# A change to a kernel

A Trainium2 kernel in raw Bass. Each change is traced through the code before it is run; then its result is given, and at the end why.

## The inputs

From the reference program:

~~~python
kernel_name = 'mk_lm_tower_d1_tok_ids1024_r4_3bb9a3'
~~~

The reference program's inputs, by name, type and shape:

~~~text
x: int32 [8, 256]
L0_tok_emb: float32 [7500, 256]
L0_tok_attn_w: float32 [4, 4, 256, 256]
L0_tok_attn_b: float32 [4, 4, 256]
L0_tok_ln_a: float32 [4, 2, 256]
L0_tok_ln_b: float32 [4, 2, 256]
L0_tok_w1: float32 [4, 256, 1024]
L0_tok_b1: float32 [4, 1024]
L0_tok_w2: float32 [4, 1024, 256]
L0_tok_b2: float32 [4, 256]
L0_tok_norm_a: float32 [256]
L0_tok_norm_b: float32 [256]
L0_attn_gamma: float32 [256]
L0_attn_w_qkv: float32 [256, 3072]
L0_attn_w_out: float32 [1024, 256]
L0_attn_pm_k: float32 [16, 16, 64]
L0_attn_pm_v: float32 [16, 16, 64]
L0_ffn_gate_w: float32 [256, 16]
L0_ffn_gate_b: float32 [16]
L0_ffn_ew1: float32 [16, 256, 512]
L0_ffn_ew3: float32 [16, 256, 512]
L0_ffn_ew2: float32 [16, 512, 256]
L0_ffn_sw1: float32 [2, 256, 512]
L0_ffn_sw3: float32 [2, 256, 512]
L0_ffn_sw2: float32 [2, 512, 256]
~~~

## The kernel

This version passes the check below. Parts that the changes do not touch are left out, as marked.

~~~python
import concourse.bass as bass
from concourse import mybir
from contextlib import ExitStack
import numpy as np
F32 = mybir.dt.float32
I32 = mybir.dt.int32
U32 = mybir.dt.uint32
ALU = mybir.AluOpType
ACT = mybir.ActivationFunctionType
AX = mybir.AxisListType
P = 128
B, S, D = 8, 256, 256
NT = S // P
KD = D // P
PAIRS = B // 2
# ... lines 16 to 24 left out
E, TOPK, HID, SHARED = 16, 2, 512, 2
N = B * S
CAP = -(-(N * TOPK * 5) // (E * 4))
# ... lines 28 to 32 left out
class Tally:
    def __init__(self, sem, per, credit=0):
        self.sem, self.per, self.credit = sem, per, credit
# ... lines 36 to 38 left out
    def up(self, ins, by=1):
        ins.then_inc(self.sem, by)
        self.n += by
    def wait(self, eng, n=None, t=None):
        base = self.base if t is None else t * self.per
        eng.wait_ge(self.sem, base + self.credit + (self.n if n is None else n))
    def whole(self):
        assert self.n == self.per, (self.sem, self.n, self.per)
def embed_and_encoder(nc, io, h, wqkv, wout, s_w2):
    ctx = ExitStack()
    with ctx:
        sb = lambda name, shape, dt=F32: ctx.enter_context(nc.sbuf_tensor(name, shape, dt))
        pb = lambda name, shape: ctx.enter_context(nc.psum_tensor(name, shape, F32))
        sem = lambda name: ctx.enter_context(nc.semaphore(name))
# ... lines 53 to 56 left out
        w1 = [w[:, 2048:4096].rearrange("p (k n) -> p k n", k=KD) for w in weights]
# ... lines 58 to 61 left out
        idx = sb("idx", [P, B * NT], I32)
        idxf = sb("idxf", [P, B * NT])
        idxn = sb("idxn", [P, B * NT])
        idxu = sb("idxu", [P, B * NT], U32)
        pe_sb = sb("pe_sb", [P, NT, D])
# ... lines 67 to 73 left out
        yT = [sb(f"yT{a}", [P, KD, S]) for a in range(2)]
# ... lines 75 to 88 left out
        order, ring = [], [0]
        def use(u, b=None):
            if b is None:
                b = ring[0] % 4
                ring[0] += 1
            order.append((u, b))
# ... lines 95 to 97 left out
        use((0, "yT", 0), 5)
        use((1, "yT", 0), 6)
        use((0, "q", 0)), use((0, "k", 0)), use((0, "v", 0), 4)
        use_group(0)
        use((1, "q", 0), 5), use((1, "k", 0), 6), use((1, "v", 0), 7)
        for g in range(1, 9):
            if g < 8:
                use_group(g)
            if g == 5:
# ... lines 107 to 116 stand in the diff
            if g == 7:
                use((0, "y2T", 0), 6)
        use((1, "rT", 0))
        for i in range(1, 4):
            use((0, "w1", i))
        use((1, "wo", 0))
        use((0, "w2", 0), 4)
        use((1, "y2T", 0), 7)
        for i in range(4):
            use((1, "w1", i))
        use((1, "w2", 0), 7)
        place = {u: (b, sum(c == b for _, c in order[:n])) for n, (u, b) in enumerate(order)}
# ... lines 129 to 135 stand in the diff
        s_free = [sem(f"s_free{i}") for i in range(8)]
        NLOAD = 3
        FIRST = 4 + 2 + B + 2 * 5
        names = dict(yn1_ready=2, yn2_ready=2, max_ready=32, rb_ready=2,
                     var1_ready=2, var2_ready=2, sd1_ready=2, sd2_ready=2, dve_step=26)
        sems = {n: sem(n) for n in names}
        def tallies():
            return {n: Tally(sems[n], per) for n, per in names.items()}
        def acquire(pe, t, u):
            b, use = place[u]
            pe.wait_ge(s_free[b], t * USES[b] + use + 1)
            return bank[b]
        def filled(ins, u):
            ins.then_inc(s_full[place[u][0]], 1)
        def take(eng, t, u):
            b, use = place[u]
            eng.wait_ge(s_full[b], t * USES[b] + use + 1)
            return bank[b]
        def release(ins, u):
            ins.then_inc(s_free[place[u][0]], 1)
# ... lines 156 to 165 left out
        def _(sp):
            sp.dma_start(idx[:], io["idx"]).then_inc(s_idx, 16)
            sp.dma_start(pe_sb[:], io["pe"]).then_inc(s_const, 16)
            sp.dma_start(ident[:], io["ident"]).then_inc(s_const, 16)
            sp.dma_start(qmask[:], io["qmask"]).then_inc(s_const, 16)
            for l in range(L):
                if l >= 2:
                    sp.wait_ge(sems["dve_step"], FIRST + names["dve_step"] * (l - 1) * PAIRS)
# ... lines 174 to 176 left out
            sp.dma_start(wqkv[:], io["wqkv"]).then_inc(s_w2, 16)
            sp.dma_start(wout[:], io["wout"]).then_inc(s_w2, 16)
        @block.gpsimd
        def _(pool):
            nc.gpsimd.memset(half[:], 0.5).then_inc(sems["sd1_ready"], 1)
# ... lines 182 to 188 stand in the diff
                nc.gpsimd.tensor_tensor(sd[a][:], mv[a][:, :, 1], half[:], ALU.pow).then_inc(sems[f"sd{k}_ready"], 1)
            for a in range(2):
                root(tallies(), 1, a, 0)
            for l2, lp, p, t in turns(pool):
                for k, turn in ((1, t + 1), (2, t)):
# ... lines 194 to 196 left out
        def _(pe):
            pe.wait_ge(s_const, 48)
            def transposed(t, u, src, T, ready, n):
                g = acquire(pe, t, u)
                T[ready].wait(pe, n, t)
# ... lines 202 to 206 left out
            for a in range(2):
                transposed(0, (a, "yT", 0), yn1[a], tallies(), "yn1_ready", a + 1)
            for l2, lp, p, t in turns(pe):
# ... lines 210 to 213 left out
                def feature_major(a, name, w):
                    g = acquire(pe, t, (a, name, 0))
                    for m in range(KD):
                        for k in range(KD):
                            last = pe.matmul(g[:, m * S:(m + 1) * S], w[:, k, m * P:(m + 1) * P],
                                             yT[a][:, k, :], start=(k == 0), stop=(k == KD - 1))
                    filled(last, (a, name, 0))
                def token_major(a, name, src, w, kt):
                    g = acquire(pe, t, (a, name, 0))
# ... lines 223 to 227 left out
                def scores(grp):
# ... lines 229 to 235 left out
                    for odd in range(2):
                        for j in range(4):
                            if not odd:
                                gs.append(acquire(pe, t, units[j]))
# ... lines 240 to 245 left out
                def turn_probs(u):
                    a, i = divmod(u, 16)
                    g = acquire(pe, t, (a, "pt", i))
# ... lines 249 to 253 left out
                def pv(u):
                    a, i = divmod(u, 16)
                    if i == 0:
                        acquire(pe, t, (a, "o", 0))
# ... lines 258 to 267 left out
                def ffn_up(a, i):
                    evacuated(pe, t, (a, "y2T", 0))
                    g = acquire(pe, t, (a, "w1", i))
                    for m in range(2):
                        f = 2 * i + m
                        for k in range(KD):
                            last = pe.matmul(g[:, m * S:(m + 1) * S], w1[lp][:, k, f * P:(f + 1) * P],
                                             yT[a][:, k, :], start=(k == 0), stop=(k == KD - 1))
                    filled(last, (a, "w1", i))
                def ffn_down(a):
                    g = acquire(pe, t, (a, "w2", 0))
                    for i in range(NT):
                        for f in range(FT):
                            if i == 0 and f % 2 == 0:
                                evacuated(pe, t, (a, "w1", f // 2))
# ... lines 283 to 285 left out
                def qkv(a):
                    evacuated(pe, t, (a, "yT", 0))
                    feature_major(a, "q", wq)
                    feature_major(a, "k", wk)
                    token_major(a, "v", yT[a], wv, KD)
# ... lines 291 to 297 left out
                scores(0)
                qkv(1)
                for grp in range(1, 9):
                    if grp < 8:
                        scores(grp)
                    if grp == 5:
# ... lines 304 to 313 stand in the diff
                    if grp == 7:
                        transposed(t, (0, "y2T", 0), yn2[0], T, "yn2_ready", 1)
                pv(30)
                pv(31)
                r_T(1)
                for i in range(1, 4):
                    ffn_up(0, i)
                project_out(1)
                ffn_down(0)
                transposed(t, (1, "y2T", 0), yn2[1], T, "yn2_ready", 2)
                for a in range(2):
                    transposed(t + 1, (a, "yT", 0), yn1[a], T, "yn1_ready", a + 1)
                for i in range(4):
                    ffn_up(1, i)
                ffn_down(1)
        @block.scalar
        def _(act):
            for l2, lp, p, t in turns(act):
# ... lines 332 to 334 left out
                def y_out(a, name, ln):
                    u = (a, name, 0)
                    g = take(act, t, u)
                    for k in range(KD):
                        last = nc.scalar.activation(yT[a][:, k, :], g[:, k * S:(k + 1) * S], ACT.Identity,
                                                    scale=cols[lp][:, C_LNA + 2 * ln + k:C_LNA + 2 * ln + k + 1],
                                                    bias=cols[lp][:, C_LNB + 2 * ln + k:C_LNB + 2 * ln + k + 1])
                    release(last, u)
                def exps(u):
                    a, i = divmod(u, 16)
                    un = (a, "S", i)
                    T["max_ready"].wait(act, u + 1)
# ... lines 347 to 352 left out
                    release(last, un)
                def copy_pt(u):
                    un = (u // 16, "pt", u % 16)
                    g = take(act, t, un)
                    release(nc.scalar.activation(pts[u % 4][:], g[:].rearrange("p (x k s) -> p x k s", x=2, k=NT), ACT.Copy), un)
                def r_out(a):
                    u = (a, "rT", 0)
                    g = take(act, t, u)
                    release(nc.scalar.activation(rT[a][:], g[:], ACT.Copy), u)
                def relu(a, i):
                    u = (a, "w1", i)
                    g = take(act, t, u)
# ... lines 365 to 368 left out
                    release(last, u)
                def k_out(a):
                    u = (a, "k", 0)
                    g = take(act, t, u)
# ... lines 373 to 375 left out
                    release(last, u)
                act.wait_ge(s_w[lp], l2 * (16 * NLOAD) + 16 * NLOAD)
                y_out(0, "yT", 0)
                y_out(1, "yT", 0)
                k_out(0)
                for j in range(4):
                    exps(j)
                k_out(1)
                for grp in range(1, 9):
                    for j in range(4):
                        if grp < 8:
# ... lines 387 to 396 stand in the diff
                y_out(1, "y2T", 1)
                relu(1, 1)
                relu(1, 3)
        @block.vector
        def _(dve):
# ... lines 402 to 404 left out
            step = sems["dve_step"]
            nc.vector.tensor_copy(idxf[:], idx[:]).then_inc(step, 1)
            dve.wait_ge(step, 1)
            nc.vector.tensor_scalar(idxn[:], idxf[:], 0.0, float(V), ALU.is_lt, ALU.mult).then_inc(step, 1)
            dve.wait_ge(step, 2)
            nc.vector.tensor_tensor(idxf[:], idxf[:], idxn[:], ALU.add).then_inc(step, 1)
            dve.wait_ge(step, 3)
            nc.vector.tensor_scalar(idxn[:], idxf[:], 0.0, float(V - 1), ALU.max, ALU.min).then_inc(step, 1)
            dve.wait_ge(step, 4)
            nc.vector.tensor_copy(idxu[:], idxn[:]).then_inc(s_idx, 1)
# ... lines 415 to 425 stand in the diff
                chain.wait(dve)
                chain.up(nc.vector.memset(scratch[:, 8:], 0.0))
            def stats_of(chain, k, a, seq):
                after_held(chain)
                for i in range(NT):
                    last = nc.vector.bn_stats(stats[a][:, i, :], h[:, seq, i, :])
                chain.up(last)
# ... lines 433 to 436 left out
            def normalise(chain, T, k, a, seq, t):
                T[f"sd{k}_ready"].credit = 2 - k
                T[f"sd{k}_ready"].wait(dve, a + 1, t)
                chain.up(nc.vector.tensor_scalar(den[a][:], sd[a][:], float((D / (D - 1)) ** 0.5), TOK_EPS, ALU.mult, ALU.add))
                chain.wait(dve)
                chain.up(nc.vector.reciprocal(rstd[a][:], den[a][:]))
                chain.wait(dve)
                for i in range(NT):
                    last = nc.vector.tensor_scalar((yn1, yn2)[k - 1][a][:, i, :], h[:, seq, i, :], mv[a][:, i, 0:1],
                                                   rstd[a][:, i:i + 1], ALU.subtract, ALU.mult)
                last.then_inc(sems[f"yn{k}_ready"], 1)
            for a in range(2):
# ... lines 449 to 454 stand in the diff
                for x in T.values():
                    x.turn(t)
                T["dve_step"].credit = FIRST
                chain = T["dve_step"]
                ahead = lambda a: ((p + 1) & (PAIRS - 1)) * 2 + a
                def q_out(a):
                    u = (a, "q", 0)
                    g = take(dve, t, u)
                    for x in range(STRIP):
                        for m in range(KD):
                            last = nc.vector.tensor_scalar(qm[a][:, x, m, :], g[:, m * S:(m + 1) * S],
                                                           cols[lp][:, C_BQ + m:C_BQ + m + 1], qmask[:, x:x + 1],
                                                           ALU.add, ALU.mult)
                    release(last, u)
                def v_out(a):
                    u = (a, "v", 0)
                    g = take(dve, t, u)
                    gv = g[:].rearrange("p (i n x d) -> p i n x d", i=NT, x=2, d=DK)
                    bv = rows[lp][:, R_BV, :].rearrange("p (n x d) -> p n x d", x=2, d=DK)
                    for i in range(NT):
                        for x in range(2):
                            last = nc.vector.tensor_tensor(v[a][:, i, :, x, x * DK:(x + 1) * DK], gv[:, i, :, x, :],
                                                           bv[:, :, x, :], ALU.add)
                    release(last, u)
                def row_max(u):
                    a, i = divmod(u, 16)
                    g = take(dve, t, (a, "S", i))
# ... lines 482 to 485 left out
                def copy_pt(u):
                    un = (u // 16, "pt", u % 16)
                    g = take(dve, t, un)
                    release(nc.vector.tensor_copy(pts[u % 4][:], g[:].rearrange("p (x k s) -> p x k s", x=2, k=NT)), un)
                def recips(a):
                    evacuated(dve, t, (a, "S", 15))
                    chain.up(nc.vector.reciprocal(rinv[a][:], rsum[a][:]))
                    chain.wait(dve)
                    nc.vector.tensor_copy(rb[a][:], rinv[a][:].rearrange("p (i n x) -> p i n x", i=NT, x=1)
                                          .to_broadcast((P, NT, H, DK))).then_inc(sems["rb_ready"], 1)
                def o_norm(a):
                    evacuated(dve, t, (a, "rT", 0))
                    g = take(dve, t, (a, "o", 0))
                    release(nc.vector.tensor_tensor(oT[a][:].rearrange("p k s -> p (k s)"), g[:],
                                                    rT[a][:].rearrange("p k s -> p (k s)"), ALU.mult), (a, "o", 0))
                def residual(a, name, row):
                    u = (a, name, 0)
                    g = take(dve, t, u)
                    ins = nc.vector.tensor_tensor(h[:, 2 * p + a], h[:, 2 * p + a], g[:].rearrange("p (i d) -> p i d", i=NT), ALU.add)
                    release(ins, u)
                    evacuated(dve, t, u)
                    return nc.vector.tensor_tensor(h[:, 2 * p + a], h[:, 2 * p + a],
                                                   rows[lp][:, row:row + 1, :].to_broadcast((P, NT, D)), ALU.add)
                def relu(a, i):
                    u = (a, "w1", i)
                    g = take(dve, t, u)
                    for m in range(2):
                        f = 2 * i + m
                        last = nc.vector.tensor_scalar(aT[a][:, f, :], g[:, m * S:(m + 1) * S],
                                                       cols[lp][:, C_B1 + f:C_B1 + f + 1], 0.0, ALU.add, ALU.max)
                    release(last, u)
                def residual_add(a, name, row):
                    chain.up(residual(a, name, row))
# ... lines 519 to 557 left out
def windowed_attention(nc, io, h, wqkv, wout, s_w2):
    ctx = ExitStack()
    with ctx:
        sb = lambda name, shape, dt=F32: ctx.enter_context(nc.sbuf_tensor(name, shape, dt))
        pb = lambda name, shape: ctx.enter_context(nc.psum_tensor(name, shape, F32))
        sem = lambda name: ctx.enter_context(nc.semaphore(name))
# ... lines 564 to 578 left out
        yT = [sb(f"w_yT{a}", [P, KD, S]) for a in range(2)]
# ... lines 580 to 590 left out
        scratch = sb("w_scratch", [P, 17])
        bank = [pb(f"w_bank{i}", [P, 512]) for i in range(8)]
        NEXT = 1
        second = [(1, n, i, 0) for n in "qkv" for i in range(4)]
        first = [(0, n, i, NEXT) for n in "qkv" for i in range(4)]
        between = {(0, 3): second[:3]}
# ... lines 597 to 607 stand in the diff
        def use(u, b=None):
            if b is None:
                b = ring[0] % 4
                ring[0] += 1
            order.append((u, b))
        for g in range(9):
# ... lines 614 to 618 left out
            for j in range(4):
# ... lines 620 to 624 left out
                for *u, _ in between.get((g, j), ()):
# ... lines 626 to 630 left out
        ahead_units = [tuple(u[:3]) for key in sorted(between) for u in between[key] if u[3]]
# ... lines 632 to 645 left out
        s_const = sem("w_const")
        s_full = [sem(f"w_full{i}") for i in range(8)]
        s_free = [sem(f"w_free{i}") for i in range(8)]
        NORM = 2 * 13
        names = dict(yn_ready=2, max_ready=32, rb_ready=8, var_ready=4, sd_ready=4, dve_step=40 + NORM)
        sems = {n: sem("w_" + n) for n in names}
        FIRST = 1 + NORM
# ... lines 653 to 658 left out
        def acquire(pe, t, u):
            b, use = place[u]
            pe.wait_ge(s_free[b], base(u, t) + use + 1)
            return bank[b]
        def filled(ins, u):
            ins.then_inc(s_full[place[u][0]], signals(u))
        def take(eng, t, u):
            b, use = place[u]
            eng.wait_ge(s_full[b], base(u, t) + use + 1)
            return bank[b]
        def release(ins, u):
            ins.then_inc(s_free[place[u][0]], signals(u))
# ... lines 671 to 686 left out
        @block.gpsimd
        def _(pool):
            nc.gpsimd.memset(expo[:, 0, :], 0.5).then_inc(sems["sd_ready"], 1)
            nc.gpsimd.memset(expo[:, 1, :], -0.5).then_inc(sems["sd_ready"], 1)
            pool.wait_ge(sems["sd_ready"], 2)
# ... lines 692 to 700 stand in the diff
                    ins.then_inc(sems["sd_ready"], 1)
        @block.tensor
        def _(pe):
            pe.wait_ge(s_const, 16 * NCONST)
            pe.wait_ge(s_w2, 32)
            def project(u, t):
# ... lines 707 to 709 left out
                if n == "yT":
                    g = acquire(pe, t, u)
                    tallies(t)["yn_ready"].wait(pe, 1 + a)
# ... lines 713 to 717 left out
                if n == "q" and i == 0:
                    evacuated(pe, t, (a, "yT", 0))
                g = acquire(pe, t, u)
                if n in "qk":
                    for x in range(2):
                        m = "qk".index(n) * CT + 2 * i + x
                        for k in range(KD):
                            last = pe.matmul(g[:, x * S:(x + 1) * S], wqkv[:, k, m * P:(m + 1) * P],
                                             yT[a][:, k, :], start=(k == 0), stop=(k == KD - 1))
                else:
                    w, half = divmod(i, 2)
                    for k in range(KD):
                        last = pe.matmul(g[:], yT[a][:, k, w * P:(w + 1) * P],
# ... lines 731 to 733 left out
            def project_out(a, t):
                u = (a, "wo", 0)
                g = acquire(pe, t, u)
# ... lines 737 to 745 left out
            for t, final in turns(pe):
                T = tallies(t)
                def scores(grp):
                    a, w = grp // 4, (grp % 4) // 2
                    units = [(a, "S", 4 * (grp % 4) + j) for j in range(4)]
                    gs = [acquire(pe, t, u) for u in units] if grp % 4 == 0 else []
                    for x in range(2):
                        for j in range(4):
                            if not x and grp % 4:
                                gs.append(acquire(pe, t, units[j]))
# ... lines 756 to 761 left out
                def turn_probs(u):
                    a, i = divmod(u, 16)
                    g = acquire(pe, t, (a, "pt", i))[:].rearrange("p (x k s) -> p x k s", x=2, k=2)
# ... lines 765 to 769 left out
                def pv(u):
                    a, i = divmod(u, 16)
                    grp = u // 4
                    if u % 4 == 0:
                        acquire(pe, t, (a, "o", i // 4))
# ... lines 775 to 786 left out
                def r_T(grp):
                    u = (grp // 4, "rT", grp % 4)
                    g = acquire(pe, t, u)
                    T["rb_ready"].wait(pe, grp + 1)
# ... lines 791 to 797 left out
                for grp in range(9):
# ... lines 799 to 802 left out
                    for j in range(4):
# ... lines 804 to 808 left out
                        fill(between.get((grp, j), ()))
# ... lines 810 to 815 left out
        def _(act):
            act.wait_ge(s_const, 16 * NCONST)
            def evacuate(u, t):
                a, n, i = u
                if n == "yT":
                    g = take(act, t, u)
                    for k in range(KD):
                        last = nc.scalar.activation(yT[a][:, k, :], g[:, k * S:(k + 1) * S], ACT.Copy, scale=gamma[:, k:k + 1])
                    release(last, u)
                if n == "q":
                    g = take(act, t, u)
                    release(nc.scalar.activation(qT[a][:, 2 * i:2 * i + 2, :], g[:].rearrange("p (x s) -> p x s", x=2),
                                                 ACT.Copy, scale=float(DH2 ** -0.5)), u)
                if n == "v" and i % 2 == 0:
                    g = take(act, t, u)
                    release(nc.scalar.activation(v[a][:, i // 2, 0:512], g[:], ACT.Copy), u)
            for u in ahead_units:
                evacuate(u, 0)
            for t, final in turns(act):
# ... lines 835 to 839 left out
                def exps(u):
                    a, i = divmod(u, 16)
                    un = (a, "S", i)
                    T["max_ready"].wait(act, u + 1)
# ... lines 844 to 849 left out
                    release(last, un)
                def copy_pt(u):
                    un = (u // 16, "pt", u % 16)
                    g = take(act, t, un)[:].rearrange("p (x k s) -> p x k s", x=2, k=2)
                    nc.scalar.activation(pts[u % 4][0:PM, :, 1, :], g[0:PM, :, 1, :], ACT.Copy)
                    release(nc.scalar.activation(pts[u % 4][:, :, 0, :], g[:, :, 0, :], ACT.Copy), un)
                def r_out(grp):
                    u = (grp // 4, "rT", grp % 4)
                    g = take(act, t, u)
                    release(nc.scalar.activation(rT[grp % 2][:], g[:].rearrange("p (m s) -> p m s", m=4), ACT.Copy), u)
                for grp in range(9):
# ... lines 861 to 865 left out
                    for j in range(4):
                        if grp >= 1 and j % 2:
                            copy_pt(4 * (grp - 1) + j)
                        fill(between.get((grp, j), ()))
# ... lines 870 to 872 left out
        def _(dve):
# ... lines 874 to 882 left out
            def after_held(chain):
                chain.wait(dve)
                chain.up(nc.vector.memset(scratch[:, 8:9], 0.0))
            def stats_of(chain, a, s, mvs):
                after_held(chain)
                for i in range(NT):
                    last = nc.vector.bn_stats(stats[a][:, i, :], h[:, s, i, :])
                chain.up(last)
                after_held(chain)
                for i in range(NT):
# ... lines 893 to 899 stand in the diff
                chain.wait(dve)
                for i in range(NT):
                    last = nc.vector.tensor_scalar(h[:, s, i, :], h[:, s, i, :], mv[a][:, i, 0:1],
                                                   rstd[a][:, i:i + 1], ALU.subtract, ALU.mult)
                chain.up(last)
            def affine(chain, s):
                chain.wait(dve)
                chain.up(nc.vector.tensor_tensor(h[:, s], h[:, s], normab[:, 0:1, :].to_broadcast((P, NT, D)), ALU.mult))
                chain.wait(dve)
                chain.up(nc.vector.tensor_tensor(h[:, s], h[:, s], normab[:, 1:2, :].to_broadcast((P, NT, D)), ALU.add))
            def norms(chain, a, s):
                chain.up(stats_of(chain, a, s, mv2))
                chain.wait(dve)
                chain.up(nc.vector.tensor_scalar(den[a][:], mv2[a][:, :, 1], LN_EPS, RMS_EPS, ALU.add, ALU.mult))
# ... lines 914 to 920 stand in the diff
                last.then_inc(sems["yn_ready"], 1)
            def norm_step(chain, t, n, a):
                T = tallies(t)
                T["sd_ready"].credit = 2
                s = 2 * t + a
                if n == 0:
                    stats_of(chain, a, s, mv).then_inc(sems["var_ready"], 1)
                if n == 1:
                    encoder_norm(chain, T, a, s)
                if n == 2:
                    affine(chain, s)
                if n == 3:
# ... lines 933 to 940 stand in the diff
                    g = take(dve, t, u)
                    release(nc.vector.tensor_copy(kT[a][:, 2 * i:2 * i + 2, :, PM:],
                                                  g[:].rearrange("p (x w s) -> p x w s", x=2, w=2)), u)
                if n == "v" and i % 2:
                    g = take(dve, t, u)
                    release(nc.vector.tensor_copy(v[a][:, i // 2, 512:], g[:]), u)
                if n == "wo":
                    g = take(dve, t, u)
# ... lines 949 to 955 stand in the diff
                evacuate(u, 0)
            for t, final in turns(dve):
                T = tallies(t)
                chain = T["dve_step"]
                chain.credit = FIRST
                def link(ins):
                    chain.up(ins)
                def after():
                    chain.wait(dve)
# ... lines 965 to 968 left out
                def mask_scores(u):
                    a, i = divmod(u, 16)
                    g = take(dve, t, (a, "S", i))
                    gv = g[:, 0:2 * KEYS2].rearrange("p (x s) -> p x s", x=2)
                    link(nc.vector.tensor_tensor(gv, gv, mask[:].to_broadcast((P, 2, KEYS2)), ALU.add))
                def row_max(u):
                    a, i = divmod(u, 16)
# ... lines 976 to 980 left out
                def copy_pt(u):
                    un = (u // 16, "pt", u % 16)
                    g = take(dve, t, un)[:].rearrange("p (x k s) -> p x k s", x=2, k=2)
                    nc.vector.tensor_copy(pts[u % 4][0:PM, :, 1, :], g[0:PM, :, 1, :])
                    release(nc.vector.tensor_copy(pts[u % 4][:, :, 0, :], g[:, :, 0, :]), un)
# ... lines 986 to 992 left out
                def o_norm(grp):
                    a, w, half = grp // 4, (grp % 4) // 2, grp % 2
                    evacuated(dve, t, (a, "rT", grp % 4))
                    g = take(dve, t, (a, "o", grp % 4))
                    release(nc.vector.tensor_tensor(oT[a][:, 4 * half:4 * half + 4, w * P:(w + 1) * P],
                                                    g[:].rearrange("p (m s) -> p m s", m=4), rT[grp % 2][:],
                                                    ALU.mult), (a, "o", grp % 4))
                for grp in range(9):
# ... lines 1001 to 1006 left out
                    for j in range(4):
                        if grp >= 1 and j % 2 == 0:
                            copy_pt(4 * (grp - 1) + j)
                        fill(between.get((grp, j), ()))
                        if (grp, j) in norm_at and not final:
                            norm_step(chain, t + 1, *norm_at[grp, j])
# ... lines 1013 to 1019 left out
class Ring:
# ... lines 1021 to 1025 left out
    def acquire(self, pe, t, u):
        b, use = self.place[u]
        pe.wait_ge(self.free[b], t * self.uses + use + 1)
        return self.banks[b]
    def filled(self, ins, u):
        ins.then_inc(self.full[self.place[u][0]], 1)
    def take(self, eng, t, u):
        b, use = self.place[u]
        eng.wait_ge(self.full[b], t * self.uses + use + 1)
        return self.banks[b]
    def release(self, ins, u):
        ins.then_inc(self.free[self.place[u][0]], 1)
    def evacuated(self, eng, t, u):
        b, use = self.place[u]
        eng.wait_ge(self.free[b], t * self.uses + use + 2)
class Chain:
    def __init__(self, eng, sem):
        self.eng, self.sem, self.n = eng, sem, 0
    def __call__(self, ins):
        ins.then_inc(self.sem, 1)
        self.n += 1
        self.eng.wait_ge(self.sem, self.n)
class ExpertLoads:
    def __init__(self, nc, io, XS, sb, sem):
# ... lines 1050 to 1052 left out
        self.s_up = [sem(f"e_up{a}") for a in range(2)]
        self.s_down = [sem(f"e_down{a}") for a in range(2)]
        self.s_rows = [sem(f"e_rows{a}") for a in range(2)]
        self.s_scat = sem("e_scat")
    def up(self, sp, e, a):
        sp.dma_start(self.we[a][:, 0:4 * HID], self.io["experts"][e, :, 0:4 * HID].rearrange("e p n -> p (e n)")).then_inc(self.s_up[a], 16)
    def down(self, sp, e, a):
        sp.dma_start(self.we[a][:, 4 * HID:], self.io["experts"][e, :, 4 * HID:].rearrange("e p n -> p (e n)")).then_inc(self.s_down[a], 16)
    def places(self, sp, e, a):
        full = CAP // P
        src = self.XS.rearrange("(e r) d -> e r d", e=E)[e]
        sp.dma_start(self.rows[a][:, 0:full, :], src[:, 0:full * P, :].rearrange("e (i p) d -> p (e i) d", p=P)).then_inc(self.s_rows[a], 16)
        sp.dma_start(self.rows[a][0:CAP - full * P, full, :], src[:, full * P:, :].rearrange("e r d -> (e r) d")).then_inc(self.s_rows[a], 16)
def mixture(nc, io, h):
    XS = nc.dram_tensor("expert_rows", [E * CAP, D], F32).ap()
    YS = nc.dram_tensor("expert_outs", [E * CAP + 1, D], F32).ap()
    T16 = B * NT
    with ExitStack() as ctx:
# ... lines 1071 to 1078 left out
        with ExitStack() as c2:
            sb2 = lambda name, shape, dt=F32: c2.enter_context(nc.sbuf_tensor(name, shape, dt))
            xT = sb2("xT_all", [P, KD, N])
            shared = sb2("shared", [P, SHARED, 6 * HID])
            s_shared = c2.enter_context(nc.semaphore("m_shared"))
            keys = sb2("keys", [P, T16, E])
            pick = [sb2(f"pick{k}", [P, T16, E]) for k in range(TOPK)]
            gate(nc, io, h, x_all, xT, ident, zeros, XS, YS, s_zero, shared, s_shared, keys, pick, wsel)
            shared_and_slots(nc, io, h, x_all, xT, ident, XS, s_zero, shared, s_shared, keys, pick, slot_u, loads)
        experts(nc, io, h, ident, XS, YS, wsel, slot_u, loads)
def gate(nc, io, h, x_all, xT, ident, zeros, XS, YS, s_zero, shared, s_shared, keys, pick, wsel):
    ctx = ExitStack()
    T16 = B * NT
    with ctx:
        sb = lambda name, shape, dt=F32: ctx.enter_context(nc.sbuf_tensor(name, shape, dt))
        sem = lambda name: ctx.enter_context(nc.semaphore(name))
        gw = sb("gw", [P, KD, E])
        gb = sb("gb", [P, 1, E])
        iota = sb("iota", [P, 1, E])
# ... lines 1098 to 1105 left out
        logit = sb("logit", [P, T16, E])
        lmax = sb("lmax", [P, T16])
        lexp = sb("lexp", [P, T16, E])
        lsum = sb("lsum", [P, T16])
        score = sb("score", [P, T16, E])
# ... lines 1111 to 1113 left out
        work = sb("g_work", [P, T16, E])
        banks = [ctx.enter_context(nc.psum_tensor(f"g_bank{i}", [P, 512], F32)) for i in range(4)]
        ring = Ring(banks, [sem(f"g_full{i}") for i in range(4)], [sem(f"g_free{i}") for i in range(4)],
                    [(0, "xT"), (1, "xT"), (0, "lg"), (1, "lg")])
        s_const, s_var, s_sd, s_xn = sem("g_const"), sem("g_var"), sem("g_sd"), sem("g_xn")
        s_step, s_lexp, s_logits, s_lsub = sem("g_step"), sem("g_lexp"), sem("g_logits"), sem("g_lsub")
        PER, FIRST = 8, 0
        block = ctx.enter_context(nc.Block())
        @block.sync
        def _(sp):
# ... lines 1124 to 1129 left out
            for r in range(0, E * CAP, 4 * P):
                sp.dma_start(XS[r:r + 4 * P, :].rearrange("(p r) d -> p r d", r=4), zeros[:]).then_inc(s_zero, 16)
            sp.dma_start(YS[E * CAP:, :], zeros[0:1, 0, :]).then_inc(s_zero, 16)
# ... lines 1133 to 1142 left out
        def _(pe):
            pe.wait_ge(s_const, 64)
            with pe.Fori(0, PAIRS) as t:
                for a in range(2):
                    g = ring.acquire(pe, t, (a, "xT"))
# ... lines 1148 to 1151 left out
                    ring.filled(last, (a, "xT"))
                for a in range(2):
                    g = ring.acquire(pe, t, (a, "lg"))
                    ring.evacuated(pe, t, (a, "xT"))
                    for i in range(NT):
                        for k in range(KD):
                            last = pe.matmul(g[:, i * E:(i + 1) * E], xs[a][:, k, i * P:(i + 1) * P], gw[:, k, :],
                                             start=(k == 0), stop=(k == KD - 1))
                    ring.filled(last, (a, "lg"))
        @block.scalar
        def _(act):
            with act.Fori(0, PAIRS) as t:
                for a in range(2):
                    g = ring.take(act, t, (a, "xT"))
# ... lines 1166 to 1171 stand in the diff
        def _(dve):
            for i in range(4):
                nc.vector.memset(scratch[:, i:i + 1], 0.0).then_inc(ring.free[i], 1)
            nc.vector.memset(scratch[:, 6:7], 0.0).then_inc(s_step, 1)
            with dve.Fori(0, PAIRS) as t:
# ... lines 1177 to 1186 left out
                for a in range(2):
# ... lines 1188 to 1194 left out
                    link(last)
                    after()
                    nc.vector.tensor_scalar(ve[a][:], mv[a][:, :, 1], LN_EPS, None, ALU.add).then_inc(s_var, 1)
                for a in range(2):
                    dve.wait_ge(s_sd, 2 * t + a + 2)
                    for i in range(NT):
                        nc.vector.tensor_scalar(x_all[:, (2 * t + a) * NT + i, :], h[:, 2 * t + a, i, :], mv[a][:, i, 0:1],
                                                rs[a][:, i:i + 1], ALU.subtract, ALU.mult)
                    for i in range(NT):
# ... lines 1204 to 1213 stand in the diff
            do = Chain(dve, s_logits)
            spread = lambda m: m[:].rearrange("p (t x) -> p t x", x=1).to_broadcast((P, T16, E))
            do(nc.vector.tensor_reduce(lmax[:], logit[:], AX.X, ALU.max))
            nc.vector.tensor_tensor(work[:], logit[:], spread(lmax), ALU.subtract).then_inc(s_lsub, 1)
            dve.wait_ge(s_const, 64)
            dve.wait_ge(s_lexp, 1)
            do(nc.vector.tensor_reduce(lsum[:], lexp[:], AX.X, ALU.add))
            do(nc.vector.reciprocal(lmax[:], lsum[:]))
            do(nc.vector.tensor_tensor(work[:], lexp[:], spread(lmax), ALU.mult))
            do(nc.vector.tensor_tensor(score[:], work[:], gb[:].to_broadcast((P, T16, E)), ALU.add))
# ... lines 1224 to 1230 left out
            for k in range(TOPK):
                do(nc.vector.tensor_tensor(pick[k][:], iota[:].to_broadcast((P, T16, E)),
                                           topf[:, :, k:k + 1].to_broadcast((P, T16, E)), ALU.is_equal))
                do(nc.vector.tensor_tensor(work[:], pick[k][:], logit[:], ALU.mult))
                do(nc.vector.tensor_reduce(wsel[k][:], work[:], AX.X, ALU.add))
            do(nc.vector.tensor_tensor(score[:], pick[0][:], pick[1][:], ALU.add))
            do(nc.vector.tensor_tensor(work[:], score[:], logit[:], ALU.mult))
            do(nc.vector.tensor_scalar(lexp[:], score[:], 1.0, -NEG, ALU.subtract, ALU.mult))
            do(nc.vector.tensor_tensor(keys[:], work[:], lexp[:], ALU.add))
def shared_and_slots(nc, io, h, x_all, xT, ident, XS, s_zero, shared, s_shared, keys, pick, slot_u, loads):
    ctx = ExitStack()
    T16 = B * NT
    STEPS = 32
    with ctx:
        sb = lambda name, shape, dt=F32: ctx.enter_context(nc.sbuf_tensor(name, shape, dt))
        sem = lambda name: ctx.enter_context(nc.semaphore(name))
        same = sb("same", [P, P])
        before = sb("before", [P, P])
# ... lines 1249 to 1266 left out
        slotm = sb("slotm", [P, T16, E])
        work = sb("s_work", [P, T16, E])
        slotf = sb("slotf", [P, T16])
        w1 = [shared[:, e, 0:KD * HID].rearrange("p (k n) -> p k n", k=KD) for e in range(SHARED)]
# ... lines 1271 to 1279 left out
        order = [(a, "up", i) for a in (0, 1) for i in range(UP)] + [(0, "down", 0), (1, "down", 0)]
        ring = Ring(banks, [sem(f"s_full{i}") for i in range(NB)], [sem(f"s_free{i}") for i in range(NB)], order)
        s_const, s_keysT, s_cnt, s_tot, s_step, s_silu = (sem(n) for n in
            ("s_const2", "s_keysT", "s_cnt", "s_tot", "s_step2", "s_silu"))
        s_tail, s_off, s_slots = sem("s_tail"), sem("s_off"), sem("s_slots")
# ... lines 1285 to 1289 left out
        def _(sp):
            for dst, src in ((same, "same"), (before, "before"), (bits, "bits"), (base, "base")):
                sp.dma_start(dst[:], io[src]).then_inc(s_const, 16)
            for a in range(2):
                loads.up(sp, slice(a, a + 1), a)
# ... lines 1295 to 1299 left out
        def _(pool):
            pool.wait_ge(s_zero, 1 + 16 * (E * CAP // (4 * P) + 1))
            pool.wait_ge(s_slots, 1)
            for j in range(T16):
                for k in range(TOPK):
                    pool.indirect_dma_start(XS, bass.IndirectOffsetOnAxis(ap=slot_u[k][:, j:j + 1], axis=0), x_all[:, j, :], None,
                                            bounds_check=E * CAP - 1, oob_is_err=False).then_inc(loads.s_scat, 16)
        @block.tensor
        def _(pe):
# ... lines 1309 to 1314 left out
            def turn(t, between):
                for a in range(2):
                    for i in range(UP):
                        u = (a, "up", i)
                        e, m = divmod(i, HT)
                        g = ring.acquire(pe, t, u)
                        for x, w in ((0, w1), (1, w3)):
                            for k in range(KD):
                                last = pe.matmul(g[:, x * S:(x + 1) * S], w[e][:, k, m * P:(m + 1) * P],
                                                 xT[:, k, bass.ds((2 * t + a) * S, S)],
                                                 start=(k == 0), stop=(k == KD - 1))
                        ring.filled(last, u)
                        between(a * UP + i)
                for a in range(2):
                    u = (a, "down", 0)
                    g = ring.acquire(pe, t, u)
                    ring.evacuated(pe, t, (a, "up", UP - 1))
                    for i in range(NT):
                        for k in range(UP):
                            e, m = divmod(k, HT)
# ... lines 1335 to 1359 left out
        def _(act):
            with act.Fori(0, PAIRS) as t:
                for a in range(2):
                    for i in range(UP):
                        n = a * UP + i
                        g = ring.take(act, t, (a, "up", i))
                        if n >= 4:
                            prev = (n - 4) // UP, "up", (n - 4) % UP
# ... lines 1368 to 1370 left out
        def _(dve):
# ... lines 1372 to 1379 left out
            def count():
                nc.vector.tensor_scalar(junk[:], kT[:], trial[:].bitcast(F32), None, ALU.is_ge, ALU.add, accum_out=cnt[:]).then_inc(s_cnt, 1)
            do(nc.vector.tensor_tensor(trial[:], found[:], bits[:, 0:1], ALU.bitwise_xor))
            count()
            FIRST = do.n
            LINKS = 3
            def turn(t, between):
                for a in range(2):
                    for i in range(UP):
                        u = (a, "up", i)
                        dve.wait_ge(s_silu, t * (2 * UP) + a * UP + i + 1)
                        g = ring.banks[ring.place[u][0]]
                        ring.release(nc.vector.tensor_tensor(gT[a][:, i, :], g[:, S:2 * S], silu[(a * UP + i) % 4][:], ALU.mult), u)
                        between(a * UP + i)
                for a in range(2):
                    u = (a, "down", 0)
                    g = ring.take(dve, t, u)
                    ring.release(nc.vector.scalar_tensor_tensor(out=h[:, 2 * t + a], in0=g[:].rearrange("p (i d) -> p i d", i=NT),
                                                                scalar=1.0 / SHARED, in1=h[:, 2 * t + a], op0=ALU.mult, op1=ALU.add), u)
            with dve.Fori(0, SEARCH) as t:
                def search(n):
# ... lines 1401 to 1408 left out
                    nc.vector.tensor_tensor(trial[:], found[:], bits[:, bass.ds(at + 1, 1)], ALU.bitwise_xor).then_inc(s_step, 1)
# ... lines 1410 to 1422 left out
            def slot_step(n):
                if n == 0:
                    dve.wait_ge(s_step, do.n)
                    dve.wait_ge(s_cnt, STEPS + 1)
                    nc.vector.tensor_scalar(gt[:], kT[:], found[:].bitcast(F32), None, ALU.is_gt, ALU.add, accum_out=cnt[:]).then_inc(s_tail, 1)
# ... lines 1428 to 1442 left out
                if n == 11:
# ... lines 1444 to 1448 left out
                    nc.vector.tensor_scalar(slots[:], run[:], float(E * CAP), None, ALU.add).then_inc(s_tail, 1)
# ... lines 1450 to 1462 left out
def experts(nc, io, h, ident, XS, YS, wsel, slot_u, loads):
# ... lines 1464 to 1468 left out
    with ctx:
        sb = lambda name, shape, dt=F32: ctx.enter_context(nc.sbuf_tensor(name, shape, dt))
        sem = lambda name: ctx.enter_context(nc.semaphore(name))
        we, rows, s_rows = loads.we, loads.rows, loads.s_rows
        w1 = [w[:, 0:KD * HID].rearrange("p (k n) -> p k n", k=KD) for w in we]
# ... lines 1474 to 1486 left out
        ring = Ring(banks, [sem(f"e_full{i}") for i in range(NB)], [sem(f"e_free{i}") for i in range(NB)], order)
        s_stored, s_acc, s_out = (sem("e_" + n) for n in ("stored", "acc", "out"))
        TURNS = E // 2
        s_back = [sem(f"e_back{s}") for s in range(B)]
# ... lines 1491 to 1505 left out
        def _(pool):
            pool.wait_ge(s_stored, 1 + 2 * 16 * E)
            for j in range(T16):
                for k in range(TOPK):
                    pool.indirect_dma_start(back[k][:, j, :], None, YS,
                                            bass.IndirectOffsetOnAxis(ap=slot_u[k][:, j:j + 1], axis=0)).then_inc(s_back[j // NT], 16)
# ... lines 1512 to 1555 left out
        def _(act):
# ... lines 1557 to 1585 left out
            act.wait_ge(s_out, 16 * B)
# ... lines 1587 to 1638 left out
def layout(x):
# ... lines 1640 to 1645 left out
    aw, w1, w2 = cut(g["L0_tok_attn_w"]), cut(g["L0_tok_w1"]), cut(g["L0_tok_w2"])
# ... lines 1647 to 1693 left out
~~~

## The check

Each version is built for the chip and then run in the instruction-level simulator with its race detector on. The run must end, and the outputs must be finite and agree with the reference within bounds. A version can fail by a data race, a semaphore race, a deadlock, NaN or inf, wrong values, a read of memory that it has not written, or a refusal by the build. The simulator fills memory that was never written with NaN and refuses most reads of bytes that still belong to an earlier tile.

## Change 1, to the kernel above

~~~diff
--- before.py
+++ after.py
@@ -107,10 +107,10 @@
                 use((0, "rT", 0))
             if g == 6:
                 use((0, "wo", 0), 6)
-            if g == 8:
-                use((0, "w1", 0), 6)
             for j in range(4):
                 u = 4 * (g - 1) + j
+                if u == 30:
+                    use((0, "w1", 0), 6)
                 use((u // 16, "pt", u % 16), 4 + u % 2)
                 if u in (2, 18):
                     use((u // 16, "o", 0), 6 + u // 16)
@@ -129,7 +129,7 @@
         USES = [sum(c == b for _, c in order) for b in range(8)]
         s_const = sem("s_const")
         s_idx = sem("s_idx")
-        s_gather = sem("s_gather")
+        s_gather = [sem(f"s_gather{s}") for s in range(B)]
         s_h = sem("s_h")
         s_w = [sem(f"s_w{i}") for i in range(2)]
         s_full = [sem(f"s_full{i}") for i in range(8)]
@@ -182,7 +182,7 @@
             pool.wait_ge(s_idx, 17)
             for j in range(B * NT):
                 pool.indirect_dma_start(h[:, j // NT, j % NT, :], None, io["emb"],
-                                        bass.IndirectOffsetOnAxis(ap=idxu[:, j:j + 1], axis=0)).then_inc(s_gather, 16)
+                                        bass.IndirectOffsetOnAxis(ap=idxu[:, j:j + 1], axis=0)).then_inc(s_gather[j // NT], 16)
             pool.wait_ge(sems["sd1_ready"], 1)
             def root(T, k, a, t):
                 T[f"var{k}_ready"].wait(pool, a + 1, t)
@@ -304,10 +304,10 @@
                         r_T(0)
                     if grp == 6:
                         project_out(0)
-                    if grp == 8:
-                        ffn_up(0, 0)
                     for j in range(4):
                         u = 4 * (grp - 1) + j
+                        if u == 30:
+                            ffn_up(0, 0)
                         turn_probs(u)
                         if u >= 2:
                             pv(u - 2)
@@ -387,10 +387,10 @@
                             exps(4 * grp + j)
                         if grp == 5 and j == 0:
                             r_out(0)
-                        if grp == 8 and j == 0:
-                            y_out(0, "y2T", 1)
                         if j % 2:
                             copy_pt(4 * (grp - 1) + j)
+                        if grp == 8 and j == 1:
+                            y_out(0, "y2T", 1)
                 r_out(1)
                 relu(0, 1)
                 relu(0, 3)
@@ -415,11 +415,13 @@
             dve.wait_ge(s_const, 48)
             for a in range(2):
                 nc.vector.memset(v[a][:], 0.0).then_inc(step, 1)
-            for s in range(B):
-                dve.wait_ge(s_gather, 16 * NT * B)
-                nc.vector.tensor_tensor(h[:, s], h[:, s], pe_sb[:], ALU.add).then_inc(step, 1)
             start = Tally(step, 0)
-            start.n = FIRST - 2 * 5
+            start.n = 6
+            def positions(s):
+                dve.wait_ge(s_gather[s], 16 * NT)
+                start.up(nc.vector.tensor_tensor(h[:, s], h[:, s], pe_sb[:], ALU.add))
+            for s in range(2):
+                positions(s)
             def link(chain, ins):
                 chain.up(ins)
             def after_held(chain):
@@ -449,6 +451,8 @@
                 stats_of(start, 1, a, a)
             for a in range(2):
                 normalise(start, tallies(), 1, a, a, 0)
+            for s in range(2, B):
+                positions(s)
             assert start.n == FIRST
             for l2, lp, p, t in turns(dve):
                 T = tallies()
@@ -597,11 +601,11 @@
         for g in range(1, 4):
             for x, j in enumerate((0, 1, 3)):
                 between[g, j] = [second[3 * g + x]]
-        between[4, 0], between[4, 1] = [(0, "yT", 0, NEXT)], [(1, "yT", 0, NEXT)]
+        between[4, 0] = [(0, "yT", 0, NEXT)]
         between[4, 3] = [first[0]]
         between[5, 0], between[5, 1], between[5, 3] = [first[1]], [first[2]], [first[3]]
         between[6, 0], between[6, 1], between[6, 3] = [first[4]], [first[5]], [(0, "wo", 0, 0)]
-        between[7, 0], between[7, 1], between[7, 3] = [first[6]], [first[7]], [first[8]]
+        between[7, 0], between[7, 1], between[7, 3] = [first[6]], [first[7]], [first[8], (1, "yT", 0, NEXT)]
         between[8, 1] = [first[9]]
         tail = first[10:]
         order, ring = [], [0]
@@ -692,9 +696,9 @@
             with pool.Fori(0, PAIRS) as t:
                 T = tallies(t)
                 for k in range(4):
-                    a = k % 2
+                    a, second = divmod(k, 2)
                     T["var_ready"].wait(pool, k + 1)
-                    if k < 2:
+                    if not second:
                         ins = nc.gpsimd.tensor_tensor(sd[a][:], mv[a][:, :, 1], expo[:, 0, :], ALU.pow)
                     else:
                         ins = nc.gpsimd.tensor_tensor(sd2[a][:], den[a][:], expo[:, 1, :], ALU.pow)
@@ -893,7 +897,7 @@
                     last = nc.vector.bn_aggr(mvs[a][:, i, :], stats[a][:, i, :])
                 return last
             def encoder_norm(chain, T, a, s):
-                T["sd_ready"].wait(dve, 1 + a)
+                T["sd_ready"].wait(dve, 1 + 2 * a)
                 chain.up(nc.vector.tensor_scalar(den[a][:], sd[a][:], float((D / (D - 1)) ** 0.5), TOK_EPS, ALU.mult, ALU.add))
                 chain.wait(dve)
                 chain.up(nc.vector.reciprocal(rstd[a][:], den[a][:]))
@@ -914,7 +918,7 @@
                 chain.wait(dve)
                 nc.vector.tensor_tensor(den[a][:], den[a][:], mv2[a][:, :, 1], ALU.add).then_inc(sems["var_ready"], 1)
             def normalise(T, a, s):
-                T["sd_ready"].wait(dve, 3 + a)
+                T["sd_ready"].wait(dve, 2 + 2 * a)
                 for i in range(NT):
                     last = nc.vector.tensor_scalar(yn[a][:, i, :], h[:, s, i, :], mv2[a][:, i, 0:1],
                                                    sd2[a][:, i:i + 1], ALU.subtract, ALU.mult)
@@ -933,8 +937,8 @@
                     norms(chain, a, s)
                 if n == 4:
                     normalise(T, a, s)
-            norm_at = {(0, 0): (0, 0), (0, 1): (0, 1), (0, 2): (1, 0), (0, 3): (2, 0), (1, 1): (1, 1), (1, 3): (2, 1),
-                       (2, 1): (3, 0), (2, 3): (3, 1), (3, 1): (4, 0), (3, 3): (4, 1)}
+            norm_at = {(0, 0): (0, 0), (0, 2): (1, 0), (0, 3): (2, 0), (1, 1): (3, 0), (1, 3): (4, 0),
+                       (2, 1): (0, 1), (2, 3): (1, 1), (3, 1): (2, 1), (3, 3): (3, 1), (4, 1): (4, 1)}
             def evacuate(u, t):
                 a, n, i = u
                 if n == "k":
@@ -949,7 +953,7 @@
                     release(nc.vector.tensor_tensor(h[:, 2 * t + a], h[:, 2 * t + a], g[:].rearrange("p (i d) -> p i d", i=NT), ALU.add), u)
             start = Tally(sems["dve_step"], 0)
             start.n = 1
-            for n, a in ((n, a) for n in range(5) for a in range(2)):
+            for n, a in ((n, a) for a in range(2) for n in range(5)):
                 norm_step(start, 0, n, a)
             assert start.n == FIRST, start.n
             for u in ahead_units:
@@ -1166,6 +1170,10 @@
                     gv = g[:].rearrange("p (k s) -> p k s", k=KD)
                     nc.scalar.activation(xs[a][:], gv, ACT.Copy)
                     ring.release(nc.scalar.activation(xT[:, :, bass.ds((2 * t + a) * S, S)], gv, ACT.Copy), (a, "xT"))
+                for a in range(2):
+                    g = ring.take(act, t, (a, "lg"))
+                    ring.release(nc.scalar.activation(logit[:, bass.ds((2 * t + a) * NT, NT), :],
+                                                      g[:, 0:NT * E].rearrange("p (i e) -> p i e", i=NT), ACT.Copy), (a, "lg"))
             act.wait_ge(s_lsub, 1)
             nc.scalar.activation(lexp[:], work[:], ACT.Exp).then_inc(s_lexp, 1)
         @block.vector
@@ -1204,10 +1212,6 @@
                         last = nc.vector.tensor_scalar(xn[a][:, i, :], h[:, 2 * t + a, i, :], mv[a][:, i, 0:1],
                                                        rs[a][:, i:i + 1], ALU.subtract, ALU.mult)
                     last.then_inc(s_xn, 1)
-                for a in range(2):
-                    g = ring.take(dve, t, (a, "lg"))
-                    ring.release(nc.vector.tensor_copy(logit[:, bass.ds((2 * t + a) * NT, NT), :],
-                                                       g[:, 0:NT * E].rearrange("p (i e) -> p i e", i=NT)), (a, "lg"))
                 assert n == PER, n
             for a in range(2):
                 dve.wait_ge(ring.free[2 + a], PAIRS + 1)
~~~

### Trace

1. Hunks in order.
 - Embed plan: unit `(0,"w1",0)` moves from the head of group 8 to just before `pt` 30, still bank 6.
 - `s_gather` becomes a list of 8 semaphores, and the indirect DMA increments `s_gather[j // NT]`.
 - PE: `ffn_up(0, 0)` moves to `u == 30`. ACT: `y_out(0,"y2T",1)` moves after `copy_pt(29)`.
 - DVE start: the position adds become `positions(s)`, two before the norms and six after.
 - Windowed plan: `(1,"yT",0,NEXT)` moves from (4,1) to (7,3) after `first[8]`. Pool order becomes `a, second = divmod(k, 2)`, the `sd_ready` waits become 1+2a and 2+2a, and `norm_at` and the startup order become a-major.
 - Gate: evacuation of the `lg` banks 2 and 3 into `logit` moves from DVE to ACT, and the DVE loop loses its `ring.take` of `lg`.

2. Bank 6 order. Does the plan match PE issue? Plan: `if u == 30: use((0,"w1",0), 6)` ahead of `pt` 30. PE: `if u == 30: ffn_up(0, 0)` ahead of `turn_probs(30)`. Both follow `(0,"y2T",0)` on bank 6 at g 7, so the indices agree.

3. Deadlock at group 8? PE issues `turn_probs(28)`, `(29)`, then `ffn_up(0,0)`, which waits for `evacuated(y2T)`. ACT does `copy_pt(29)` at j = 1, then `y_out`. `copy_pt(29)` needs only `turn_probs(29)`, already issued on PE. The position of DVE's `relu(0,0)` is left out. Wherever it stands in group 8, `ffn_up` needs no later DVE work than the pt copies already required by `pv(27)`. No cycle shows.

4. Gather. j runs 0..15 with NT = 2, so each `s_gather[s]` receives 2 × 16 = 32, and `dve.wait_ge(s_gather[s], 16 * NT)` waits for 32, the full count. The Trainium skill's DMA page says only the full increment means that all data landed, and each wait here is for a whole semaphore's total. Another use of `s_gather` in left-out lines cannot be seen.

5. Step count. FIRST = 4 + 2 + 8 + 10 = 24. Before the adds, `step` has 4 + 2 = 6, and `start.n = 6`. Two adds give 8; five links per sequence in two stats and two normalises give 18; six more adds give 24. `assert start.n == FIRST` holds. `after_held` starts with `chain.wait`, so the first stats wait for 8 and see both adds. The late adds touch `h[:, 2..7]`; the loop's chain carries credit 24, so its first wait covers them.

6. Windowed semaphores. Startup for a = 0: var 1, pool k = 0 gives (a 0, second 0), writes `sd[0]`; `norms` raises var to 2, k = 1 writes `sd2[0]`. Then k = 2 and 3 for a = 1. With credit 2, the waits 1, 2, 3, 4 pair with these in order. `norm_at` posts (0,0), (1,0), (2,0), (3,0), (4,0), then a = 1, the same sequence. `second` in the pool function is a local assigned before its test, and the list of that name is used only outside.

7. Does moving `yT` of a = 1 to (7,3) starve a reader or overwrite one? `yn[1]` is normalised at (4,1), ahead of (7,3), and `yn_ready` is raised for a = 0 first, as the wait `1 + a` needs. The projections of a = 1 from the previous contents sit in `between` (0,3) to (3,3), issued on PE well before. PE, ACT and DVE all walk `between`, and `ahead_units` follows sorted keys, so startup agrees. Nothing fails here.

8. Gate: does the final read of `logit` still wait? `for a in range(2): dve.wait_ge(ring.free[2 + a], PAIRS + 1)`: one memset plus four ACT releases make 5 = PAIRS + 1. That closes the read of `logit`. ACT reading PSUM and writing SBUF is legal, and PE's `acquire` of `lg` waits for the release. ACT takes xT 0, xT 1, lg 0, lg 1, the PE order, so there is no cycle.

9. Which waits went with the removed DVE block? `ring.take(dve, t, (a,"lg"))` waited for `full[2 + a]` ≥ t + 1. PE raises that with its last `lg` matmul, after both transposes of turn t. It therefore also told DVE that PE had finished reading `xn[0]` and `xn[1]` of turn t. The question is what now keeps the write of `xn[a]` in turn t+1 behind the transposes of turn t.

10. The t+1 path on DVE: stats with `link`/`after`, which are waits on DVE's own `s_step`; `ve` raising `s_var`; `dve.wait_ge(s_sd, 2 * t + a + 2)`; the two `x_all` writes; then directly `nc.vector.tensor_scalar(xn[a]...).then_inc(s_xn, 1)`. No wait stands between `s_sd` and `xn`. `s_sd` answers `s_var`, DVE's own signal. `xn[a]` has one copy per a, with no turn in its index.

11. Run it: turn 0 DVE writes `xn[0]`, `xn[1]`, posts `s_xn`, and goes straight to turn 1. PE at turn 0 has `xT` transposes to do, and at turn 1 must wait for ACT to free the xT banks. DVE can enter turn 1, and even turns 2 and 3, with nothing from PE or ACT; at turn 1 it overwrites `xn[0]` while the transpose of turn 0 may be pending. Before the change the two `lg` takes held it.

12. Could left-out lines hold a wait? Ten lines precede the `for a` and seven the first `link(last)`. PER = 8 fits four links per sequence (two held memsets, stats, aggregate) plus the helpers `link`, `after` and the like. The passing code needed no PE wait there, since the take supplied it. The PE lines that read `xn` are left out too, but `s_xn` is posted on `xn` and is the transposes' evident input. A hidden wait stays possible but has little room.

13. Weighing: embed and windowed parts balance by count, and the logit handover closes at `PAIRS + 1`. The removed take leaves `xn` with an unordered write after read between DVE and PE from turn 1 on. Stale or overtaken values would follow on some schedules, but the race detector should meet the missing order first. The forecast is a data race.

Verdict before the run: it fails with a data race (chance of passing: 10 in 100).

### Result

The version failed with a data race.

~~~text
RaceCondition: Single-core race (core 0)
WRITE(xn0) without proper synchronization with prior op READ(xn0) which is PE instruction #8937, but this WRITE is only synchronized with PE instructions through #8936.
Prior Instruction I-6213 :  PE Matmult wait:S[g_xn]>=R[PE_tmp_6210] out=[dt.float32@g_bank0_set:[[512, 128], [1, 128]]] in=[dt.float32@m_ident_set:[[128, 128], [1, 128]], dt.float32@xn0_set:[[512, 128], [1, 128]]] start_tensor_calc=True stop_tensor_calc=True is_transpose=True tile_size=(128, 128) tile_position=(0, 0) 
Current Instruction I-6389 : DVE TensorScalarPtr out=[dt.float32@xn0_set:[[512, 128], [1, 256]]] in=[dt.float32@h_set:R[DVE_tmp_6321][[4096, 128], [1, 256]], dt.float32@g_mv0_set:[[4, 128], [1, 1]], dt.float32@g_rs0_set:[[2, 128], [1, 1]]] op0=AluOpType.subtract reverse0=False op1=AluOpType.mult reverse1=False apply_transpose=False is_tensor_scalar_addr=False is_scalar_tensor_tensor=False is_tensor_tensor_scan=False negate_second_output=False 
~~~

## Trying a fix

Steps 9 to 11 found this: the unordered READ is PE's transpose I-6213 of xn0, the WRITE DVE's I-6389 of xn0 in a later turn. A repair must order the write behind that transpose; `ring.acquire` on xT's bank does, through ACT's release.

~~~diff
--- before.py
+++ after.py
@@ -1209,4 +1209,5 @@
                         nc.vector.tensor_scalar(x_all[:, (2 * t + a) * NT + i, :], h[:, 2 * t + a, i, :], mv[a][:, i, 0:1],
                                                 rs[a][:, i:i + 1], ALU.subtract, ALU.mult)
+                    ring.acquire(dve, t, (a, "xT"))
                     for i in range(NT):
                         last = nc.vector.tensor_scalar(xn[a][:, i, :], h[:, 2 * t + a, i, :], mv[a][:, i, 0:1],
~~~

At turn t the wait asks `ring.free[a]` for t + 1: one memset plus t ACT releases, each behind PE's `filled`. At turn 0 DVE's own memset suffices. ACT's next release needs the `s_xn` posted after the wait, so no increment overtakes it. ACT's earlier `lg` takes need nothing later from DVE, so no cycle forms. `s_step` gains no link and `PER` stays 8. The remaining risk is a second fault behind the first. Chance of passing: 88 in 100.

The patched version passed the check.

The run confirms that ordering the `xn[a]` write behind ACT's release of the previous turn's `xT` bank removes the race; the patched version was not run on a chip. It cures the fault, with `lg` still evacuated by ACT. It asks for more than the fault needs: DVE also waits for ACT's copies, where by the printed code a wait for `ring.full[a]` to reach t would do; that wait was not run. `Ring`'s count per turn rests on left-out lines. No run tested the other hunks alone.

## Why change 1 failed

The rule that decides is that a write to bytes which another engine has read needs an order behind that engine's earlier reads of them. The Trainium skill's architecture overview says that engines run in parallel, synchronise only through semaphores, and that unsynchronised access is a real hazard. Before the change DVE's `ring.take` of `lg` supplied that order. The same order is missing on a chip, where a transpose could read the next turn's values.

The trace in hindsight. Step 9 decided it, and steps 10 and 11 followed it to the buffer and the two engines in the message. Recounts hold: 6, 8, 18 and 24 in step 5, and 1 + 4 = 5 in step 8.

Some claims rested on left-out lines: in step 10 that `s_sd` answers `s_var`, in step 11 that DVE needs "nothing from PE or ACT", in step 12 that PER = 8 leaves little room for a hidden wait, and that the PE lines read `xn`. The message settles the last and shows that no hidden wait orders this pair. The patched version, with one line added, passed with the other hunks in place, so in the simulator no second fault showed behind the first.

To carry over. When a wait is removed or moves to another engine, list what else it proved on the old engine, here that PE had finished reading an SBUF operand which that engine rewrites in the next turn, and see that another wait still proves it.
